# A change to a kernel

A Trainium2 kernel in raw Bass. Each change is traced through the code before it is run; then its result is given, and at the end why.

## The inputs

From the reference program:

~~~python
kernel_name = 'mk_perceiver_d2_seqx_r4_71cb23'
~~~

The reference program's inputs, by name, type and shape:

~~~text
x: float32 [2, 256, 256]
ctx_512: float32 [2, 4096, 128]
L0_xattn_Wq: float32 [256, 256]
L0_xattn_Wkv: float32 [512, 128]
L0_xattn_Wo: float32 [256, 256]
L0_attn_conv_w: float32 [256, 1, 4]
L0_attn_conv_b: float32 [256]
L0_attn_A: float32 [256, 16]
L0_attn_Bp_w: float32 [16, 256]
L0_attn_Bp_b: float32 [16]
L0_attn_Cp_w: float32 [16, 256]
L0_attn_Cp_b: float32 [16]
L0_attn_D: float32 [256]
L0_attn_gate_w: float32 [256, 256]
L0_attn_gate_b: float32 [256]
L0_attn_out_w: float32 [256, 256]
L0_attn_out_b: float32 [256]
L0_attn_ln_g: float32 [256]
L0_attn_ln_b: float32 [256]
L0_ffn_w_freq_real: float32 [256, 256]
L0_ffn_w_freq_imag: float32 [256, 256]
L0_ffn_bias: float32 [256]
L1_xattn_Wq: float32 [256, 256]
L1_xattn_bq: float32 [256]
L1_xattn_Wk: float32 [128, 256]
L1_xattn_bk: float32 [256]
L1_xattn_Wv: float32 [128, 256]
L1_xattn_bv: float32 [256]
L1_attn_wq: float32 [256, 256]
L1_attn_bq: float32 [256]
L1_attn_wk: float32 [256, 256]
L1_attn_bk: float32 [256]
L1_attn_wv: float32 [256, 256]
L1_attn_bv: float32 [256]
L1_attn_wo: float32 [256, 256]
L1_attn_bo: float32 [256]
L1_ffn_W1: float32 [8, 1024, 256]
L1_ffn_W2: float32 [8, 256, 1024]
L1_ffn_Wr: float32 [8, 256]
~~~

## The kernel

This version passes the check below. Parts that the changes do not touch are left out, as marked.

~~~python
from contextlib import ExitStack
import numpy as np
import concourse.bass as bass
from concourse import mybir
F32 = mybir.dt.float32
F32R = mybir.dt.float32r
U32 = mybir.dt.uint32
ALU = mybir.AluOpType
ACT = mybir.ActivationFunctionType
AX = mybir.AxisListType
P = 128
B, L, D = 2, 256, 256
T = B * L
NT = T // P
QT = L // P
KF = D // P
S, LAT = 4096, 128
H, DH = 16, 16
SCALE = DH ** -0.5
EPS = 1e-5
NST, TAPS = 16, 4
E, F = 8, 1024
FT = F // P
TOPU = 5
HU = H * TOPU
GH = 4
NG = B * H // GH
KT = S // P
CK = 1024
NC = S // CK
PK = 512
NPC = B * S // PK
RB = 3 * DH
RS = 2 * RB
VW = GH * (DH + 1)
UNITS = 32
MAX_STEPS = 27
TURN_STEP = 29
PRING = 4
ARENA = 11936
TURNS = {0: 1, 1: 2, 3: 3, 4: 4, 5: 5, 6: 6}
KST, VST = 16 * 2, 16
LOADQ, LOADK = 16 * 6, 16 * 3
VECS = ("L0_attn_conv_b", "L0_attn_D", "L0_attn_gate_b", "L1_xattn_bq", "L1_xattn_bk", "L1_attn_bq", "L1_attn_bk")
PACK = (("L0_attn_gate_w", D), ("L0_attn_out_w", D), ("L0_attn_Bp_w", NST), ("L0_attn_Cp_w", NST), ("L0_attn_Bp_w", NST),
        ("L0_attn_Cp_w", NST), ("L1_xattn_Wq", D), ("L1_xattn_Wk", LAT), ("L1_attn_wq", D), ("L1_attn_wk", D),
        ("L1_attn_wv", D), ("L1_attn_wo", D), ("L1_ffn_Wr", E), ("L0_attn_conv_w", TAPS), ("L0_attn_A", NST))
AS_IS = ("L1_xattn_Wq", "L0_attn_conv_w", "L0_attn_A")
ROWS = ("L0_attn_out_b", "L0_attn_ln_g", "L0_attn_ln_b", "L0_ffn_bias", "L1_xattn_bv", "L1_attn_bv", "L1_attn_bo",
        "L1_attn_bq")
def perceiver(nc, a):
    ctx = ExitStack()
    with ctx:
        def sb(name, shape, dt=F32):
            return ctx.enter_context(nc.sbuf_tensor(name, shape, dt))
        def sem(name):
            return ctx.enter_context(nc.semaphore(name))
        ps = ctx.enter_context(nc.psum_tensor("ps", [P, 8, 512], F32))
        def f32(v):
            return v.bitcast(F32)
        k_stack = sb("k_stack", [P, 2, 2, S], F32R)
        qm_stack = sb("qm_stack", [P, 2, 2, 2 * L], F32R)
        qe_stack = sb("qe_stack", [P, 2, 2, 2 * L], F32R)
        k_hi = sb("k_hi", [P, 2, 2, PK], F32R)
        k_lo = sb("k_lo", [P, 2, 2, PK], F32R)
        xn_hi = sb("xn_hi", [P, KF, T], F32R)[:, :, :]
        xn_lo = sb("xn_lo", [P, KF, T], F32R)[:, :, :]
        nm_t = sb("nm", [P, 8], F32R)
        ident_r = sb("ident_r", [P, P], F32R)
        bc_hl = sb("bc_hl", [64, T], F32R)
        sel_n = sb("sel_n", [64, 2 * NST], F32R)
        nm4 = sb("nm4", [1, L], F32R)
        ones_r = sb("ones_r", [1, P], F32R)
        q_hi = k_stack[:, 1, 0, 0:2 * T].rearrange("p (c t) -> p c t", c=2)
        q_lo = k_stack[:, 1, 0, 2 * T:4 * T].rearrange("p (c t) -> p c t", c=2)
        ident = sb("ident", [P, P])
        X = sb("X", [P, NT, D])
        xn = sb("xn", [P, NT, D])
        xnT = sb("xnT", [P, KF, T])
        stats = sb("stats", [P, NT, 6])
        mv = sb("mv", [P, NT, 2])
        minus_half = sb("minus_half", [P, NT])
        rstd = sb("rstd", [P, NT])
        w_a = sb("w_a", [P, KF, D])
        w_kv = sb("w_kv", [P, 2 * D])
        w_o = sb("w_o", [P, NG // B, D])
        w_all = sb("w_all", [P, KF, sum(n for _, n in PACK)])
        col = [0]
        def packed(*names):
            n = sum(w for _, w in names)
            v = w_all[:, :, col[0]:col[0] + n]
            col[0] += n
            return v
        w_gate, w_out, bc_w, w_q1, w_k1 = (packed(*PACK[i:j]) for i, j in ((0, 1), (1, 2), (2, 6), (6, 7), (7, 8)))
        w5 = [packed(PACK[i]) for i in range(8, 12)]
        w_r, conv_w, a_log = (packed(PACK[i]) for i in range(12, 15))
        bc_b = sb("bc_b", [64, 1])
        vecs = sb("vecs", [P, len(VECS), KF])
        a_dec = sb("a_dec", [P, KF, NST])
# ... lines 100 to 107 left out
        def carve(*shape):
            n = int(np.prod(shape))
            v = arena[:, off[0]:off[0] + n]
            off[0] += n
            assert off[0] <= ARENA, off[0]
            names = "abcd"[:len(shape)]
            if len(shape) == 1:
                return v
            return v.rearrange("p (%s) -> p %s" % (" ".join(names), " ".join(names)),
                               **{c: s for c, s in zip(names[1:], shape[1:])})
        v_grp = carve(2, KT, VW)
        probs = carve(PRING, 512)
        o_raw = carve(NG + 1, L)
        cx = carve(2, PK)
        v_stage = carve(2, NG // B, PK // P, VW)
        mxp = carve(8, NC)
        k_full = o_raw[:, 0:NG, :].rearrange("p g l -> p (g l)").rearrange("p (r k f) -> p r k f", r=2, k=2)
        off[0] = 0
        dft = carve(5, KF, D)
        wf = carve(2, KF, D)
        uf = carve(2, KF, D)
        assert off[0] <= 2 * KT * VW + PRING * 512 + (NG + 1) * L
        off[0] = 2 * KT * VW + PRING * 512 + (NG + 1) * L
        o_sum = carve(2, L)
        o_n = carve(NG, L)
        head_ones_t = sb("head_ones", [P, P])
        head_ones = head_ones_t[:, :]
# ... lines 135 to 186 left out
        w1, w2 = (carve(KF, F), w1_1), (w2_0, w2_1)
        parts6 = k_stack[:, :, :, :].rearrange("p a b k -> p (a b k)")
        def part6(i, par, n):
            lo = (4 * par + i) * KF * F
            return parts6[:, lo:lo + KF * F].rearrange("p (a b) -> p a b", a=n)
        w1_hi, w1_lo = ([part6(i, par, KF) for par in range(2)] for i in (0, 1))
        w2_hi, w2_lo = ([part6(i, par, FT) for par in range(2)] for i in (2, 3))
        stage1 = [v[:, :, :, :].rearrange("p a b k -> p (a b) k") for v in (qm_stack, qe_stack, k_hi, k_lo)]
        h_hi = [stage1[ft // 4][:, ft % 4, :] for ft in range(FT)]
        h_lo = [stage1[2 + ft // 4][:, ft % 4, :] for ft in range(FT)]
# ... lines 197 to 214 left out
        def flat6(v):
            return v.rearrange("p a b -> p (a b)")
        umask3 = sb("umask3", [HU, H, TOPU])
        umask = sb("umask", [HU, 8])
# ... lines 219 to 221 left out
        qd = nc.dram_tensor("q_parts", [2, NG, GH * DH, L], F32, kind="Internal").ap()
        kd = nc.dram_tensor("k_parts", [2, NG, GH * DH, S], F32, kind="Internal").ap()
        vd = nc.dram_tensor("v_parts", [NG, P, KT, VW], F32, kind="Internal").ap()
        sems = {}
        def s(name):
            if name not in sems:
                sems[name] = ctx.enter_context(nc.semaphore(name))
            return sems[name]
        block = ctx.enter_context(nc.Block())
        def scaled_rows(v, n):
            return v.unsqueeze(1).to_broadcast([P, n, D])
        @block.sync
        def _(sp):
# ... lines 235 to 242 left out
            def store_parts(b, nb, n, par):
                sp.wait_ge(s("kl_done"), 2 * n + 2)
                for i, part in enumerate((k_hi, k_lo)):
                    sp.dma_start(kd[i, 4 * b:4 * b + 4, :, bass.ds(nb * PK, PK)].rearrange(
                        "(c g) r k -> (g r) c k", g=2), f32(part[:, par, :, :])).then_inc(s(f"k_out{par}"), 16)
                sp.wait_ge(s("v_done"), 2 * n + 2 + 2)
                sp.dma_start(vd[4 * b:4 * b + 4, :, bass.ds(nb * 4, 4), :].rearrange("g p k v -> p g k v"),
                             v_stage[:, par, :, :, :]).then_inc(s(f"v_out{par}"), 16)
            def load_q(buf, name, g, par):
                for ab in range(2):
                    for blk, hl in enumerate((0, 0, 1)):
                        r = blk * 2 * DH + ab * DH
                        src = qd[hl, bass.ds(g, 1)].rearrange("g (r a d) q -> d (g r) a q", a=2, d=DH)[:, :, ab, :]
                        sp.dma_start(f32(buf[r:r + DH, par, :, ab * L:(ab + 1) * L]), src).then_inc(s(f"{name}{par}"), 16)
            def load_k(g, par, c):
                for blk, hl in enumerate((0, 1, 0)):
                    src = kd[hl, bass.ds(g, 1), :, c * CK:(c + 1) * CK].rearrange("g (r d) k -> d (g r) k", d=2 * DH)
                    sp.dma_start(f32(k_stack[blk * 2 * DH:(blk + 1) * 2 * DH, par, :, c * CK:(c + 1) * CK]), src
                                 ).then_inc(s(f"ks_in{par}{c}"), 16)
            def load_v(g, par):
                sp.dma_start(v_grp[:, par, :, :], vd[bass.ds(g, 1)].rearrange("g p k v -> p (g k) v")
                             ).then_inc(s(f"vs_in{par}"), 16)
            def chunk_traffic(b, nb, par, last=False):
                n = b * NPC // B + nb
                if not last:
                    sp.wait_ge(s("kv_ready"), 4 * n + 4)
                    load_ctx(n + 2, par)
                store_parts(b, nb, n, par)
            for n in range(NPC):
# ... lines 272 to 280 left out
                elif n == 3:
                    sp.wait_ge(s("q_out"), 16 * 2 * B)
                    sp.wait_ge(s("q_zero"), 1)
                    load_q(qm_stack, "qm_in", 0, 0)
                if n in (3, 5, 7, 9):
# ... lines 286 to 289 left out
                elif n == 11:
                    for p2 in range(2):
                        sp.wait_ge(s(f"v_out{p2}"), VST * (NC + 1))
                    sp.wait_ge(s("dft_done"), 1)
                    sp.wait_ge(s("q_zero"), 2)
                    load_q(qe_stack, "qe_in", 0, 0)
                    load_v(0, 0)
                elif n == 12:
# ... lines 298 to 300 left out
            for c in range(2, NC):
                load_k(1, 1, c)
            load_q(qe_stack, "qe_in", 1, 1)
            load_v(1, 1)
            for par in range(2):
                sp.wait_ge(s(f"k_out{par}"), KST * (NPC // 2 + 1))
                sp.wait_ge(s(f"v_out{par}"), VST * (NPC // 2 + 1))
            with sp.Fori(0, NG // 2 - 1) as i:
                for par in range(2):
                    g = i * 2 + par
                    sp.wait_ge(s("mx_ready"), (g + 1) * UNITS)
                    load_q(qm_stack, "qm_in", g + 2, par)
                    for c in range(NC):
                        sp.wait_ge(s("s_ready"), 2 * KT * g + 2 * (KT // NC) * (c + 1))
                        load_k(g + 2, par, c)
                    load_q(qe_stack, "qe_in", g + 2, par)
                    sp.wait_ge(s("pv_done"), KT * (g + 1) + 2)
                    load_v(g + 2, par)
# ... lines 319 to 325 left out
            def load_w1(e, par):
                sp.dma_start(w1[par].unsqueeze(1), a["w1T"][bass.ds(e, 1)].rearrange("e (c p) f -> p e c f", p=P)
                             ).then_inc(s(f"w1_in{par}"), 16)
            def load_w2(e, par):
                sp.dma_start(w2[par].unsqueeze(1), a["w2T"][bass.ds(e, 1)].rearrange("e (c p) d -> p e c d", p=P)
                             ).then_inc(s(f"w2_in{par}"), 16)
# ... lines 332 to 350 left out
            def step(ins):
                steps[0] += 1
                ins.then_inc(s("pool_step"), 1)
                pool.wait_ge(s("pool_step"), steps[0])
            def rstd_of(k):
                pool.wait_ge(s("ln_var"), k + 1)
                pool.tensor_tensor(rstd[:, :], mv[:, :, 1], minus_half[:, :], ALU.pow).then_inc(s("ln_rstd"), 1)
            def onezero(view, conds, fill=0.0):
                step(pool.memset(view, 1.0))
                for op, base, pat, mul in conds:
                    step(pool.affine_select(out=view, in_=view, compare_op=op, fill=fill, base=base,
                                            pattern=pat, channel_multiplier=mul))
# ... lines 363 to 412 left out
            def w1_low(e, par):
                pool.wait_ge(s("w1_hi_ready"), e + 1)
                pool.tensor_tensor(flat6(w1_lo[par]), flat6(w1[par]), f32(flat6(w1_hi[par])), ALU.subtract
                                   ).then_inc(s("w1_split"), 1)
            def w2_low(e, par):
                pool.wait_ge(s("w2_hi_ready"), e + 1)
                pool.tensor_tensor(flat6(w2_lo[par]), flat6(w2[par]), f32(flat6(w2_hi[par])), ALU.subtract
                                   ).then_inc(s("w2_split"), 1)
# ... lines 421 to 436 left out
            w2_low(0, 0)
            w1_low(1, 1)
            w2_low(1, 1)
            with pool.Fori(1, E // 2) as i:
                for par in range(2):
                    w1_low(2 * i + par, par)
                    w2_low(2 * i + par, par)
        @block.scalar
        def _(act):
            act.sem_inc(s("v_done"), 2)
            act.sem_inc(s("k_copied"), 2)
            act.sem_inc(s("p_ready"), 2)
            act.sem_inc(s("o_evac"), 1)
            act.sem_inc(s("hs_ready"), 4)
            act.wait_ge(s("x_in"), 16)
            act.dma_start(wf[:, :, :, :], a["freqT"].rearrange("m (c p) n -> p m c n", p=P)).then_inc(s("dft_in"), 16)
            act.dma_start(dft[:, :, :, :], a["dft"].rearrange("m (c p) n -> p m c n", p=P)).then_inc(s("dft_in"), 16)
            def xnT_0(k):
                act.wait_ge(s("ln_tr"), TURNS[k])
                act.activation(xnT[:, 0, :], ps[:, 6, :], ACT.Copy).then_inc(s("lnT_a"), 1)
            def project_out(n, par, turn, more=True):
                act.wait_ge(s(f"k_out{par}"), KST * (turn + 1))
                for k in range(2):
                    act.wait_ge(s("kv_ready"), 4 * n + k + 1)
                    act.activation(k_hi[:, par, k, :], ps[:, 4 + k, :], ACT.Copy)
                    act.activation(k_full[:, par, k, :], ps[:, 4 + k, :], ACT.Copy).then_inc(s("k_copied"), 1)
                act.wait_ge(s(f"v_out{par}"), VST * (turn + 1))
                for k in range(2):
                    act.wait_ge(s("kv_ready"), 4 * n + k + 3)
                    for kk in range(2):
                        dst = v_stage[:, par, :, 2 * k + kk, :].rearrange("p g (j v) -> p g j v", v=DH + 1)
                        src = ps[:, 6 + k, kk * D:(kk + 1) * D].rearrange("p (g j v) -> p g j v", g=4, j=GH)
                        ins = act.activation(dst[:, :, :, 0:DH], src, ACT.Copy)
                    ins.then_inc(s("v_done"), 1)
                    if k == 1 and more:
                        act.dma_start(cx[:, par, :], a["ctxT"][:, bass.ds((n + 2) * PK, PK)]
                                      ).then_inc(s(f"cx_in{par}"), 16)
            act.wait_ge(s("v_ones"), 1)
            for n in range(2):
                project_out(n, n, 0)
            act.wait_ge(s("ln_tr"), 1)
            act.activation(xnT[:, 0, :], ps[:, 2, :], ACT.Copy).then_inc(s("lnT_a"), 1)
            for c in range(KF):
                act.wait_ge(s("q_ready"), c + 1)
                act.activation(q_hi[:, c, :], ps[:, c, :], ACT.Copy).then_inc(s("q_hi_ready"), 1)
            project_out(2, 0, 1)
            act.wait_ge(s("uf_ready"), 1)
            act.activation(uf[:, :, :, :].rearrange("p a b c -> p (a b c)"),
                           ps[:, 0:2, :].rearrange("p a b -> p (a b)"), ACT.Copy).then_inc(s("uf_done"), 1)
            project_out(3, 1, 1)
            with act.Fori(1, NPC // 4 - 1) as i:
                for u4 in range(4):
                    project_out(4 * i + u4, u4 % 2, 2 * i + u4 // 2)
            for n in range(NPC - 4, NPC):
                project_out(n, n % 2, n // 2, more=n + 2 < NPC)
            act.dma_start(w_all[:, :, :], a["packed"].rearrange("(c p) n -> p c n", p=P)).then_inc(s("w_in"), 16)
            act.dma_start(w_v1[:, :], a["wv1"]).then_inc(s("w_in"), 16)
            act.dma_start(bc_b[:, :], a["bc_b"]).then_inc(s("w_in"), 16)
            act.dma_start(vecs[:, :, :], a["vecs"]).then_inc(s("w_in"), 16)
            act.dma_start(rows[:, :, :], a["rows"].unsqueeze(0).to_broadcast([P, len(ROWS), D])
                          ).then_inc(s("w_in"), 16)
            def exp_pass(g, par):
                for st in range(KT):
                    for bk in range(2):
                        act.wait_ge(s("s_ready"), 2 * KT * g + 2 * st + bk + 1)
                        act.wait_ge(s("pv_done"), KT * g + st + 1)
                        act.activation(probs[:, (2 * st + bk) % PRING, :], ps[:, 4 + bk, :], ACT.Exp,
                                       scale=SCALE).then_inc(s("p_ready"), 1)
                    if st == 2:
                        act.wait_ge(s("pv_done"), KT * g + 2)
                        act.activation(o_raw[:, bass.ds(g, 1), :], ps[:, 7 - par, 0:L].unsqueeze(1),
                                       ACT.Copy).then_inc(s("o_evac"), 1)
            act.wait_ge(s("kl_done"), 2 * NPC)
            act.wait_ge(s("pv_zero"), 1)
            with act.Fori(0, NG // 2 - 1) as i:
                for par in range(2):
                    exp_pass(2 * i + par, par)
            for par in range(2):
                exp_pass(NG - 2 + par, par)
            act.wait_ge(s("pv_done"), KT * NG + 2)
            act.activation(o_raw[:, NG, :], ps[:, 7, 0:L], ACT.Copy).then_inc(s("o_evac"), 1)
            act.wait_ge(s("w_in"), 16 * 5)
            act.activation(a_dec[:, :, :], a_log[:, :, :], ACT.Exp).then_inc(s("act_step"), 1)
            act.wait_ge(s("act_step"), 1)
            act.activation(a_dec[:, :, :], a_dec[:, :, :], ACT.Exp, scale=-1.0).then_inc(s("a_dec_ready"), 1)
            xnT_0(1)
            for c in range(KF):
                act.wait_ge(s("conv_ready"), c + 1)
                act.activation(u[:, c, :], conv[:, c, :], ACT.Silu).then_inc(s("u_ready"), 1)
            for c in range(KF):
                act.wait_ge(s("gate_mm"), c + 1)
                act.activation(gate[:, c, :], ps[:, c, :], ACT.Silu, bias=vecs[:, GB, c:c + 1]
                               ).then_inc(s("gate_ready"), 1)
            for n in range(NST):
                act.wait_ge(s("c_ready"), n + 1)
                if n >= 2:
                    act.wait_ge(s("hc_ready"), 2 * (n - 1))
                act.activation(c_bc[:, n % 2, :], ps[:, 2 + n % 2, :], ACT.Copy).then_inc(s("c_bc_ready"), 1)
            xnT_0(3)
            def w1_high(e, par, i):
                act.wait_ge(s(f"w1_in{par}"), 16 * (i + 1))
                act.activation(flat6(w1_hi[par]), flat6(w1[par]), ACT.Copy).then_inc(s("w1_hi_ready"), 1)
            def w2_high(e, par, i):
                act.wait_ge(s(f"w2_in{par}"), 16 * (i + 1))
                act.activation(flat6(w2_hi[par]), flat6(w2[par]), ACT.Copy).then_inc(s("w2_hi_ready"), 1)
            xnT_0(4)
            for c in range(KF):
                act.wait_ge(s("q1_mm"), c + 1)
                act.activation(q1T[:, c, :], ps[:, c, :], ACT.Identity, bias=vecs[:, BQ1, c:c + 1]
                               ).then_inc(s("q1_ready"), 1)
            for b in range(B):
                for un in range(8):
                    k = b * 8 + un
                    act.wait_ge(s("s4_ready"), k + 1)
                    if k >= 2:
                        act.wait_ge(s("av4_done"), k - 1)
                        act.wait_ge(s("p4_summed"), k - 1)
                    act.activation(p4[:, k % 2, :], ps[:, 4 + 2 * (k % 2):6 + 2 * (k % 2), :].rearrange(
                        "p a b -> p (a b)"), ACT.Exp).then_inc(s("p4_ready"), 1)
            xnT_0(5)
            for c in range(KF):
                act.wait_ge(s("qk5_mm"), c + 1)
                ins = act.activation(qT5[:, c, :], ps[:, c, :], ACT.Identity, bias=vecs[:, BQ5, c:c + 1])
            ins.then_inc(s("q5_ready"), 1)
            for c in range(KF):
                act.wait_ge(s("qk5_mm"), c + 3)
                ins = act.activation(kT5[:, c, :], ps[:, 2 + c, :], ACT.Identity, bias=vecs[:, BK5, c:c + 1])
            ins.then_inc(s("k5_ready"), 1)
            w1_high(0, 0, 0)
            for b in range(B):
                act.wait_ge(s("ss5_ready"), b + 1)
                act.wait_ge(s("nm5_ready"), b + 1)
                act.activation(p5[0:HU, b, :], ps[0:HU, 2 + b, 0:L], ACT.Exp, scale=SCALE, bias=c5[0:HU, b, 0:1],
                               accum_out=sum5[0:HU, b:b + 1]).then_inc(s("p5_ready"), 1)
            xnT_0(6)
            w2_high(0, 0, 0)
            act.wait_ge(s("r_ready"), 1)
            act.activation(p6.rearrange("p a b -> p (a b)"), r6.rearrange("p a b -> p (a b)"), ACT.Exp
                           ).then_inc(s("r_exp"), 1)
            def expert(e, between):
                for ft in range(FT):
                    act.wait_ge(s("hm_ready"), FT * e + ft + 1)
                    act.wait_ge(s("h_split"), FT * e + ft + 1)
                    act.activation(h_f[:, ft % 4, :], ps[:, ft % 4, :], ACT.Silu).then_inc(s("hs_ready"), 1)
                    if ft in between:
                        between[ft]()
            def w2_next(e, par, i):
                act.wait_ge(s("y_ready"), e)
                w2_high(e + 1, 1 - par, i)
# ... lines 586 to 593 left out
        def _(pe):
            def mm(out, lhsT, rhs, start=True, stop=True):
                return pe.matmul(out, lhsT, rhs, start=start, stop=stop, skip_group_check=True)
            pe.sem_inc(s("pv_done"), 2)
            def transpose_xn(k, bank=6):
                pe.wait_ge(s("ln_xn"), TURNS[k])
                for c in range(KF):
                    for j in range(NT):
                        ins = pe.transpose(ps[:, bank + c, j * P:(j + 1) * P], xn[:, j, c * P:(c + 1) * P], ident[:, :])
                ins.then_inc(s("ln_tr"), 1)
                pe.wait_ge(s("lnT_a"), TURNS[k])
                pe.wait_ge(s("lnT_d"), TURNS[k])
            def project(par, i, m):
                n = 2 * i + par
                if m == 0:
                    pe.wait_ge(s(f"cx_in{par}"), 16 * (i + 1))
                if m < 2:
                    pe.wait_ge(s("k_copied"), 2 * n + m + 1)
                    ins = mm(ps[:, 4 + m, :], w_kv[:, m * P:(m + 1) * P], cx[:, par, :])
                else:
                    pe.wait_ge(s("v_done"), 2 * n + m - 1)
                    for kk in range(2):
                        t = 2 * (m - 2) + kk
                        ins = mm(ps[:, 4 + m, kk * D:(kk + 1) * D], cx[:, par, t * P:(t + 1) * P], w_kv[:, D:2 * D])
                ins.then_inc(s("kv_ready"), 1)
            pe.wait_ge(s("wkv_in"), 16)
            for n in range(2):
                for m in range(4):
                    project(n, 0, m)
            pe.wait_ge(s("pool_step"), 3)
            transpose_xn(0, 2)
            pe.wait_ge(s("w0_in"), 16)
            for m in range(KF):
                for c in range(KF):
                    ins = mm(ps[:, m, :], w_a[:, c, m * P:(m + 1) * P], xnT[:, c, :], c == 0, c == KF - 1)
                ins.then_inc(s("q_ready"), 1)
            for m in range(4):
                project(0, 1, m)
            pe.wait_ge(s("dft_in"), 32)
            pe.wait_ge(s("q_hi_ready"), KF)
            pe.wait_ge(s("q_lo_ready"), KF)
            terms = (((0, 0), (1, 2)), ((0, 1), (1, 0)))
            for r in range(2):
                for m in range(KF):
                    n = 0
                    for wi, ti in terms[r]:
                        for c in range(KF):
                            ins = mm(ps[:, r, m * D:(m + 1) * D], wf[:, wi, c, m * P:(m + 1) * P], dft[:, ti, c, :],
                                     n == 0, n == 3)
                            n += 1
            ins.then_inc(s("uf_ready"), 1)
            for m in range(4):
                project(1, 1, m)
            pe.wait_ge(s("uf_done"), 1)
            for m in range(KF):
                n = 0
                for r in range(2):
                    for c in range(KF):
                        ins = mm(ps[:, 2, m * D:(m + 1) * D], dft[:, 3 + r, c, m * P:(m + 1) * P], uf[:, r, c, :],
                                 n == 0, n == 3)
                        n += 1
            ins.then_inc(s("m_mm"), 1)
            def max_half(g, par, k):
                un, hf = k // 2, k % 2
                c, j, qt = un // 8, (un % 8) // 2, un % 2
                if k == 0:
                    pe.wait_ge(s(f"qm_in{par}"), LOADQ * grp(g, par))
                if k % 16 == 0:
                    pe.wait_ge(s(f"ks_in{par}{c}"), LOADK * grp(g, par))
                if k == 0 and not (isinstance(g, int) and g == 0):
                    pe.wait_ge(s("nm_row"), g)
                if hf == 0:
                    pe.wait_ge(s("mx_used"), UNITS * g + un + 1)
                q0 = (j % 2) * L + qt * P
                k0 = c * CK + hf * 512
                ins = mm(ps[:, 2 * (un % 2) + hf, :], qm_stack[0:RS, par, j // 2, q0:q0 + P],
                         k_stack[0:RS, par, j // 2, k0:k0 + 512])
                if hf == 1:
                    ins.then_inc(s("mx_ready"), 1)
            def grp(g, par):
                if isinstance(g, int):
                    return g // 2 + 1
                return loads[0]
            loads = [None]
            def max_turn(g):
                pe.wait_ge(s("nm_ready"), g + 1)
                for c in range(8):
                    ins = mm(ps[0:1, c // 4, (c % 4) * P:(c % 4 + 1) * P], nm_t[:, c:c + 1], ident_r[:, :])
                ins.then_inc(s("nmt_ready"), 1)
            def scores(g, par, st, bk):
                if st == 0 and bk == 0:
                    pe.wait_ge(s(f"qe_in{par}"), LOADQ * grp(g, par))
                    pe.wait_ge(s("nm_row"), (g + 1))
                pe.wait_ge(s("p_ready"), 2 * KT * g + 2 * st + bk + 1)
                for ab in range(2):
                    ins = mm(ps[:, 4 + bk, ab * L:(ab + 1) * L],
                             k_stack[0:RS + 1, par, bk, st * P:(st + 1) * P],
                             qe_stack[0:RS + 1, par, bk, ab * L:(ab + 1) * L])
                ins.then_inc(s("s_ready"), 1)
            def values(g, par, st):
                if st == 0:
                    pe.wait_ge(s(f"vs_in{par}"), 16 * grp(g, par))
                    pe.wait_ge(s("o_evac"), g + 1)
                pe.wait_ge(s("p_ready"), 2 * KT * g + 2 * st + 4)
                for j in range(GH):
                    ins = mm(ps[32 * j:32 * j + DH + 1, 6 + par, 0:L],
                             v_grp[:, par, st, j * (DH + 1):(j + 1) * (DH + 1)],
                             probs[:, (2 * st + j // 2) % PRING, (j % 2) * L:(j % 2 + 1) * L], st == 0, st == KT - 1)
                ins.then_inc(s("pv_done"), 1)
            def halves_at(st, slot):
                return [k for k in range(2 * UNITS) if 3 * k * MAX_STEPS // (2 * UNITS) == 3 * st + slot]
            def group_pass(g, par, following, load_now, load_next):
                def max_part(st, slot):
                    if following:
                        loads[0] = load_next
                        for k in halves_at(st, slot):
                            max_half(g + 1, 1 - par, k)
                def scores_part(st, bk):
                    if st + 1 < KT:
                        loads[0] = load_now
                        scores(g, par, st + 1, bk)
                    elif following:
                        loads[0] = load_next
                        scores(g + 1, 1 - par, 0, bk)
                for st in range(KT):
                    scores_part(st, 0)
                    max_part(st, 0)
                    scores_part(st, 1)
                    max_part(st, 1)
                    if following and st == TURN_STEP:
                        max_turn(g + 1)
                    loads[0] = load_now
                    values(g, par, st)
                    max_part(st, 2)
            un = 0
            for n in range(4, NPC):
                for m in range(4):
                    project(n % 2, n // 2, m)
                    if n >= 5 and m >= 1 and un < UNITS:
                        if un == 0:
                            pe.wait_ge(s("m_ready"), 1)
                        max_half(0, 0, 2 * un)
                        max_half(0, 0, 2 * un + 1)
                        un += 1
            max_turn(0)
            pe.wait_ge(s("k_copied"), 2 * NPC + 2)
            pe.wait_ge(s("v_done"), 2 * NPC + 2)
            pe.wait_ge(s("pv_zero"), 1)
            pe.wait_ge(s("ones_rows"), 2)
            for bk in range(2):
                scores(0, 0, 0, bk)
            with pe.Fori(0, NG // 2 - 1) as i:
                group_pass(2 * i, 0, True, i + 1, i + 1)
                group_pass(2 * i + 1, 1, True, i + 1, i + 2)
            group_pass(NG - 2, 0, True, NG // 2, NG // 2)
            group_pass(NG - 1, 1, False, NG // 2, NG // 2)
            pe.wait_ge(s("o_evac"), NG + 2)
            pe.wait_ge(s("masks_ready"), 1)
            for g in range(NG):
                if g >= 2:
                    pe.wait_ge(s("o_norm"), g - 1)
                mm(ps[:, g % 2, 0:L], head_ones, o_raw[:, g + 1, :]).then_inc(s("o_sums"), 1)
            pe.wait_ge(s("wo_in"), 16 * GH)
            for j in range(NT):
                b = j // QT
                pe.wait_ge(s("o_norm"), 4 * (b + 1))
                for g in range(4):
                    ins = mm(ps[:, 2 + j // 2, (j % 2) * D:(j % 2 + 1) * D], o_n[:, 4 * b + g, (j % 2) * P:(j % 2 + 1) * P],
                             w_o[:, g, :], g == 0, g == 3)
            ins.then_inc(s("y1_ready"), 1)
            transpose_xn(1)
            pe.wait_ge(s("w_in"), 16 * 5)
            for m in range(KF):
                for c in range(KF):
                    ins = mm(ps[:, m, :], w_gate[:, c, m * P:(m + 1) * P], xnT[:, c, :], c == 0, c == KF - 1)
                ins.then_inc(s("gate_mm"), 1)
            pe.wait_ge(s("u_ready"), KF)
            for c in range(KF):
                ins = mm(ps[0:64, 2, :], bc_w[:, c, :], u[:, c, :], c == 0, c == KF - 1)
            ins.then_inc(s("bc_mm"), 1)
            pe.wait_ge(s("gate_ready"), KF)
            pe.wait_ge(s("bc_ready"), 1)
            def add_states(n):
                for c in range(KF):
                    k = KF * n + c
                    pe.wait_ge(s("hc_ready"), k + 1)
                    mm(ps[:, 4 + c, :], ident[:, :], hc[:, k % 4, :], n == 0, n == NST - 1).then_inc(s("hc_used"), 1)
            for n in range(NST):
                if n >= 2:
                    pe.wait_ge(s("b_used"), n - 1)
                mm(ps[:, n % 2, :], sel_n[:, n:n + 1].to_broadcast([64, P]), bc_hl[:, :]).then_inc(s("b_ready"), 1)
                if n >= 2:
# ... lines 786 to 818 left out
            for b in range(B):
                pe.wait_ge(s("c4_in"), 32 * (b + 1))
                for un in range(8):
                    k = b * 8 + un
                    qt, c = un // 4, un % 4
                    if k >= 2:
                        pe.wait_ge(s("mx4_used"), k - 1)
                    if b and un < 2:
                        pe.wait_ge(s("p4_ready"), 8 * b)
                    for hf in range(2):
# ... lines 829 to 836 left out
                def scores4(un):
                    k = b * 8 + un
                    if un >= 2:
                        pe.wait_ge(s("p4_ready"), k - 1)
                    for t in range(4):
                        kt = 4 * un + t
                        o = ps[:, 4 + 2 * (k % 2) + t // 2, (t % 2) * L:(t % 2 + 1) * L]
                        mm(o, ctxT[:, kt * P:(kt + 1) * P], qpT[:, b * L:(b + 1) * L], True, False)
                        ins = mm(o, ones_r[:, :], nm4[:, :], False, True)
                    ins.then_inc(s("s4_ready"), 1)
                def values4(un):
                    k = b * 8 + un
                    pe.wait_ge(s("p4_ready"), k + 1)
                    for t in range(4):
                        kt = 4 * un + t
                        ins = mm(ps[:, 0, 0:L], ctxN[:, kt, :], p4[:, k % 2, t * L:(t + 1) * L], kt == 0, kt == KT - 1)
                    ins.then_inc(s("av4_done"), 1)
# ... lines 854 to 945 left out
            with pe.Fori(0, E // 2) as i:
                for par in range(2):
# ... lines 948 to 959 left out
                    for ft in range(FT):
                        pe.wait_ge(s("h_split"), FT * e + ft + 1 + 4)
                        for j in range(NT):
                            n = 0
                            for v, w in ((h_hi, w2_hi), (h_hi, w2_lo), (h_lo, w2_hi)):
                                ins = mm(ps[:, 4 + j, 0:D], v[ft][:, j * P:(j + 1) * P], w[par][:, ft, :],
                                         ft == 0 and n == 0, ft == FT - 1 and n == 2)
                                n += 1
                    ins.then_inc(s("y_ready"), 1)
        @block.vector
        def _(dve):
            steps = [0]
            def step(ins):
                steps[0] += 1
                ins.then_inc(s("dve_step"), 1)
                dve.wait_ge(s("dve_step"), steps[0])
            dve.sem_inc(s("mx_used"), 2)
            dve.sem_inc(s("y_used"), NT)
            dve.sem_inc(s("h_split"), 4)
            def tiles(bank):
                return ps[:, bank:bank + 2, :].rearrange("p a (b d) -> p (a b) d", d=D)
            def layernorm(k, src, transposed=True):
                for j in range(NT):
                    ins = dve.bn_stats(stats[:, j, :], src[:, j, :])
                step(ins)
                for j in range(NT):
                    ins = dve.bn_aggr(mv[:, j, :], stats[:, j, :])
                step(ins)
                dve.tensor_scalar(mv[:, :, 1], mv[:, :, 1], EPS, None, ALU.add).then_inc(s("ln_var"), 1)
                dve.wait_ge(s("ln_rstd"), k + 1)
                for j in range(NT):
                    ins = dve.tensor_scalar(xn[:, j, :], src[:, j, :], mv[:, j, 0:1], rstd[:, j:j + 1],
                                            ALU.subtract, ALU.mult)
                if not transposed:
                    step(ins)
                    return
                ins.then_inc(s("ln_xn"), 1)
            def xnT_1(k):
                dve.wait_ge(s("ln_tr"), TURNS[k])
                dve.tensor_copy(xnT[:, 1, :], ps[:, 7, :]).then_inc(s("lnT_d"), 1)
            dve.memset(v_stage, 1.0).then_inc(s("v_ones"), 1)
            dve.wait_ge(s("x_in"), 16)
            layernorm(0, X)
            dve.memset(f32(qm_stack[:, :, :, :]), 0.0).then_inc(s("q_zero"), 1)
            dve.wait_ge(s("ln_tr"), 1)
            dve.tensor_copy(xnT[:, 1, :], ps[:, 3, :]).then_inc(s("lnT_d"), 1)
            for c in range(KF):
                dve.wait_ge(s("q_hi_ready"), c + 1)
                dve.tensor_tensor(q_lo[:, c, :], ps[:, c, :], f32(q_hi[:, c, :]), ALU.subtract
                                  ).then_inc(s("q_lo_ready"), 1)
            dve.memset(f32(qe_stack[:, :, :, :]), 0.0).then_inc(s("q_zero"), 1)
            dve.memset(w_o[:, :, :], 0.0).then_inc(s("wo_zero"), 1)
            dve.memset(f32(k_stack[RS:RS + 1, 0, :, :]), 1.0).then_inc(s("ones_rows"), 1)
            dve.wait_ge(s("q_out"), 16 * 2 * B)
            dve.memset(f32(k_stack[RS:RS + 1, 1, :, :]), 1.0).then_inc(s("ones_rows"), 1)
            dve.wait_ge(s("m_mm"), 1)
            dve.tensor_copy(m_dft[:, :, :].rearrange("p a b -> p (a b)"), ps[:, 2, :]).then_inc(s("m_ready"), 1)
            dve.wait_ge(s("m_ready"), 1)
            dve.sem_inc(s("dft_done"), 1)
            def max_pass(g, par):
                for un in range(UNITS):
                    c, j, qt = un // 8, (un % 8) // 2, un % 2
                    dve.wait_ge(s("mx_ready"), UNITS * g + un + 1)
                    dve.tensor_reduce(mxp[:, 2 * j + qt, c:c + 1],
                                      ps[:, 2 * (un % 2):2 * (un % 2) + 2, :].rearrange("p a b -> p (a b)"),
                                      AX.X, ALU.max).then_inc(s("mx_used"), 1)
                dve.wait_ge(s("mx_used"), UNITS * (g + 1) + 2)
                dve.tensor_reduce(nm_t[:, :], mxp, AX.X, ALU.max, negate=True).then_inc(s("nm_ready"), 1)
                dve.wait_ge(s("nmt_ready"), g + 1)
                dve.tensor_copy(qe_stack[RS:RS + 1, par, :, :], ps[0:1, 0:2, :]).then_inc(s("nm_row"), 1)
            dve.wait_ge(s("q_zero"), 2)
            max_pass(0, 0)
            dve.wait_ge(s("v_done"), 2 * NPC + 2)
            dve.memset(ps[:, 6:8, 0:L], 0.0).then_inc(s("pv_zero"), 1)
            with dve.Fori(0, NG // 2 - 1) as i:
                for par in range(2):
                    max_pass(2 * i + par + 1, 1 - par)
            max_pass(NG - 1, 1)
            for g in range(NG):
                dve.wait_ge(s("o_sums"), g + 1)
                step(dve.reciprocal(o_sum[:, g % 2, :], ps[:, g % 2, 0:L]))
                dve.tensor_tensor(o_n[:, g, :], o_raw[:, g + 1, :], o_sum[:, g % 2, :], ALU.mult
                                  ).then_inc(s("o_norm"), 1)
            dve.wait_ge(s("y1_ready"), 1)
            step(dve.tensor_tensor(X[:, :, :], X[:, :, :], tiles(2), ALU.add))
            layernorm(1, X)
            for c in range(KF):
                step(dve.memset(xpad[:, c, :, 0:TAPS - 1], 0.0))
            dve.wait_ge(s("ln_tr"), 2)
            xnT_1(1)
            dve.wait_ge(s("lnT_d"), 2)
            dve.wait_ge(s("lnT_a"), 2)
            dve.wait_ge(s("w_in"), 16 * 5)
            for c in range(KF):
                step(dve.tensor_copy(xpad[:, c, :, TAPS - 1:], xnT[:, c, :].rearrange("p (b l) -> p b l", b=B)))
                cv = conv[:, c, :].rearrange("p (b l) -> p b l", b=B)
                step(dve.tensor_scalar(cv, xpad[:, c, :, 0:L], conv_w[:, c, 0:1], vecs[:, CB, c:c + 1],
                                       ALU.mult, ALU.add))
                for t in range(1, TAPS):
                    ins = dve.scalar_tensor_tensor(cv, xpad[:, c, :, t:t + L], conv_w[:, c, t:t + 1], cv,
                                                   ALU.mult, ALU.add)
                    if t < TAPS - 1:
                        step(ins)
                ins.then_inc(s("conv_ready"), 1)
            dve.wait_ge(s("bc_mm"), 1)
            step(dve.tensor_scalar(bcf[0:64, :], ps[0:64, 2, :], bc_b[:, 0:1], None, ALU.add))
            step(dve.tensor_copy(bc_hl[:, :], bcf[0:64, :]))
            dve.tensor_tensor(bc_hl[32:64, :], bcf[32:64, :], f32(bc_hl[32:64, :]), ALU.subtract
                              ).then_inc(s("bc_ready"), 1)
            dve.wait_ge(s("u_ready"), KF)
            dve.wait_ge(s("a_dec_ready"), 1)
            k = 0
            for n in range(NST):
                dve.wait_ge(s("b_ready"), n + 1)
                if n >= 2:
                    dve.wait_ge(s("h_ready"), KF * (n - 1))
                for c in range(KF):
                    ins = dve.tensor_tensor(b_in[:, 2 * (n % 2) + c, :], u[:, c, :], ps[:, n % 2, :], ALU.mult)
                    if c == KF - 1:
                        ins.then_inc(s("b_used"), 1)
                dve.wait_ge(s("b_used"), n + 1)
                for c in range(KF):
                    if k >= 4:
                        dve.wait_ge(s("hc_ready"), k - 3)
                    for b in range(B):
                        ins = dve.tensor_tensor_scan(h_st[:, k % 4, b * L:(b + 1) * L],
                                                     a_dec[:, c, n:n + 1].to_broadcast([P, L]),
                                                     b_in[:, 2 * (n % 2) + c, b * L:(b + 1) * L], 0.0, ALU.mult, ALU.add)
                    ins.then_inc(s("h_ready"), 1)
                    k += 1
            dve.wait_ge(s("h_ready"), k)
# ... lines 1091 to 1104 left out
            def add_rows(i):
                step(dve.tensor_tensor(X[:, :, :], X[:, :, :], scaled_rows(rows[:, i, :], NT), ALU.add))
# ... lines 1107 to 1255 left out
_LAYOUT = {
# ... lines 1257 to 1266 left out
def dft_tables():
    k = np.arange(D)
    w = 2 * np.pi * ((k[:, None] * k[None, :]) % D) / D
    c, sn = np.cos(w), np.sin(w)
    return np.stack([c, sn, -sn, c / D, sn / D]).astype(np.float32)
def kernel(**inputs):
    import concourse.bacc as _bacc
# ... lines 1274 to 1288 left out
    for name, v in arrays.items():
        a[name[3:]] = nc.dram_tensor(name, v.shape, mybir.dt.from_np(v.dtype), kind="ExternalInput").ap()
    a["out"] = nc.dram_tensor("out", (T, D), F32, kind="ExternalOutput").ap()
    perceiver(nc, a)
    r = _run(nc, [arrays], core_ids=[0])
    return r.results[0]["out"].reshape(B, L, D)
~~~

## The check

Each version is built for the chip and then run in the instruction-level simulator with its race detector on. The run must end, and the outputs must be finite and agree with the reference within bounds. A version can fail by a data race, a semaphore race, a deadlock, NaN or inf, wrong values, a read of memory that it has not written, or a refusal by the build. The simulator fills memory that was never written with NaN and refuses most reads of bytes that still belong to an earlier tile. The race detector takes semaphore waits and drains, with what follows from them, as order. Queue order serves between TensorE's matmuls and transposes, except in the row-tile case below; on another engine it does not order a compute instruction's write after an earlier compute instruction's read, whatever the distance. It also counts as data races, when nothing orders them, two engines on one PSUM bank and 32-partition quadrant, reads included; two matmuls from different row tiles of one tiling mode into one bank and quadrant; and two Pool instructions in which different Q7 cores both read or both write the same 16 partitions, the cores being counted from each operand's start partition. A wait on an engine's compute instruction covers its earlier compute instructions. Most reads of SBUF or PSUM bytes last written under another tensor's name are refused, padding included.

## Change 1, to the kernel above

~~~diff
--- before.py
+++ after.py
@@ -34,8 +34,8 @@
 RS = 2 * RB
 VW = GH * (DH + 1)
 UNITS = 32
-MAX_STEPS = 27
-TURN_STEP = 29
+MAX_SLOTS = 86
+TURN_SLOT = 29, 2
 PRING = 4
 ARENA = 11936
 TURNS = {0: 1, 1: 2, 3: 3, 4: 4, 5: 5, 6: 6}
@@ -495,24 +495,31 @@
             act.dma_start(vecs[:, :, :], a["vecs"]).then_inc(s("w_in"), 16)
             act.dma_start(rows[:, :, :], a["rows"].unsqueeze(0).to_broadcast([P, len(ROWS), D])
                           ).then_inc(s("w_in"), 16)
-            def exp_pass(g, par):
+            def max_row(g, par):
+                act.wait_ge(s("nmt_ready"), g + 1)
+                act.activation(qe_stack[RS:RS + 1, par, 1, :], ps[0:1, 1, :], ACT.Copy).then_inc(s("nm_row_b"), 1)
+            def exp_pass(g, par, following=True):
                 for st in range(KT):
                     for bk in range(2):
                         act.wait_ge(s("s_ready"), 2 * KT * g + 2 * st + bk + 1)
                         act.wait_ge(s("pv_done"), KT * g + st + 1)
                         act.activation(probs[:, (2 * st + bk) % PRING, :], ps[:, 4 + bk, :], ACT.Exp,
                                        scale=SCALE).then_inc(s("p_ready"), 1)
+                    if st == TURN_SLOT[0] and following:
+                        max_row(g + 1, 1 - par)
                     if st == 2:
                         act.wait_ge(s("pv_done"), KT * g + 2)
                         act.activation(o_raw[:, bass.ds(g, 1), :], ps[:, 7 - par, 0:L].unsqueeze(1),
                                        ACT.Copy).then_inc(s("o_evac"), 1)
+            act.wait_ge(s("q_zero"), 2)
+            max_row(0, 0)
             act.wait_ge(s("kl_done"), 2 * NPC)
             act.wait_ge(s("pv_zero"), 1)
             with act.Fori(0, NG // 2 - 1) as i:
                 for par in range(2):
                     exp_pass(2 * i + par, par)
             for par in range(2):
-                exp_pass(NG - 2 + par, par)
+                exp_pass(NG - 2 + par, par, par == 0)
             act.wait_ge(s("pv_done"), KT * NG + 2)
             act.activation(o_raw[:, NG, :], ps[:, 7, 0:L], ACT.Copy).then_inc(s("o_evac"), 1)
             act.wait_ge(s("w_in"), 16 * 5)
@@ -662,6 +669,7 @@
                     pe.wait_ge(s(f"ks_in{par}{c}"), LOADK * grp(g, par))
                 if k == 0 and not (isinstance(g, int) and g == 0):
                     pe.wait_ge(s("nm_row"), g)
+                    pe.wait_ge(s("nm_row_b"), g)
                 if hf == 0:
                     pe.wait_ge(s("mx_used"), UNITS * g + un + 1)
                 q0 = (j % 2) * L + qt * P
@@ -684,12 +692,11 @@
                 if st == 0 and bk == 0:
                     pe.wait_ge(s(f"qe_in{par}"), LOADQ * grp(g, par))
                     pe.wait_ge(s("nm_row"), (g + 1))
+                if st == 0 and bk == 1:
+                    pe.wait_ge(s("nm_row_b"), g + 1)
                 pe.wait_ge(s("p_ready"), 2 * KT * g + 2 * st + bk + 1)
-                for ab in range(2):
-                    ins = mm(ps[:, 4 + bk, ab * L:(ab + 1) * L],
-                             k_stack[0:RS + 1, par, bk, st * P:(st + 1) * P],
-                             qe_stack[0:RS + 1, par, bk, ab * L:(ab + 1) * L])
-                ins.then_inc(s("s_ready"), 1)
+                mm(ps[:, 4 + bk, :], k_stack[0:RS + 1, par, bk, st * P:(st + 1) * P], qe_stack[0:RS + 1, par, bk, :]
+                   ).then_inc(s("s_ready"), 1)
             def values(g, par, st):
                 if st == 0:
                     pe.wait_ge(s(f"vs_in{par}"), 16 * grp(g, par))
@@ -701,13 +708,15 @@
                              probs[:, (2 * st + j // 2) % PRING, (j % 2) * L:(j % 2 + 1) * L], st == 0, st == KT - 1)
                 ins.then_inc(s("pv_done"), 1)
             def halves_at(st, slot):
-                return [k for k in range(2 * UNITS) if 3 * k * MAX_STEPS // (2 * UNITS) == 3 * st + slot]
+                return [k for k in range(2 * UNITS) if k * MAX_SLOTS // (2 * UNITS) == 3 * st + slot]
             def group_pass(g, par, following, load_now, load_next):
                 def max_part(st, slot):
                     if following:
                         loads[0] = load_next
                         for k in halves_at(st, slot):
                             max_half(g + 1, 1 - par, k)
+                        if (st, slot) == TURN_SLOT:
+                            max_turn(g + 1)
                 def scores_part(st, bk):
                     if st + 1 < KT:
                         loads[0] = load_now
@@ -720,8 +729,6 @@
                     max_part(st, 0)
                     scores_part(st, 1)
                     max_part(st, 1)
-                    if following and st == TURN_STEP:
-                        max_turn(g + 1)
                     loads[0] = load_now
                     values(g, par, st)
                     max_part(st, 2)
@@ -1026,7 +1033,7 @@
                 dve.wait_ge(s("mx_used"), UNITS * (g + 1) + 2)
                 dve.tensor_reduce(nm_t[:, :], mxp, AX.X, ALU.max, negate=True).then_inc(s("nm_ready"), 1)
                 dve.wait_ge(s("nmt_ready"), g + 1)
-                dve.tensor_copy(qe_stack[RS:RS + 1, par, :, :], ps[0:1, 0:2, :]).then_inc(s("nm_row"), 1)
+                dve.tensor_copy(qe_stack[RS:RS + 1, par, 0, :], ps[0:1, 0, :]).then_inc(s("nm_row"), 1)
             dve.wait_ge(s("q_zero"), 2)
             max_pass(0, 0)
             dve.wait_ge(s("v_done"), 2 * NPC + 2)
~~~

### Trace

1. The diff, hunk by hunk.
 - Constants: `MAX_STEPS` and `TURN_STEP` go; `MAX_SLOTS = 86` and `TURN_SLOT = 29, 2` come.
 - Scalar: new `max_row` copies `ps[0:1, 1, :]` (bank 1) to `qe_stack[RS:RS + 1, par, 1, :]` and increments the new `nm_row_b`. It is called once before the loop and at st 29 of each pass with `following`.
 - Tensor, `max_half`: a second wait, on `nm_row_b`.
 - Tensor, `scores`: a wait for bk 1, and one 512-column matmul in place of two of 256.
 - Tensor, `halves_at`/`max_part`: new spread of halves; `max_turn` moves to slot 2.
 - Vector: the copy shrinks to bank 0 and qe index 0.

2. Spread of halves. The test is `k * MAX_SLOTS // (2 * UNITS) == 3 * st + slot`. With UNITS 32, k=0 gives 0 and k=32 gives 2752//64=43 (st 14, slot 1). k=63 gives 5418//64=84 (st 28, slot 0). Each k has one slot in 0..84, all below 96, and k rises with the slot. TURN_SLOT is 3*29+2=89, after slot 84. All 64 halves therefore precede `max_turn(g + 1)` in TensorE's program. No name of the removed constants remains in the printed code.

3. Can the turn's new place deadlock? At st=29 PE issues `scores(st 30, bk)`, which waits `p_ready >= 64g+60+bk+1`. With the initial 2 from ACT, that needs the exponent of st 29, bk. Then `values(29)` waits `64g+62`, which is both exponents of st 29. Only then comes `max_turn(g+1)`, which waits `nm_ready >= g+2`.
 ACT runs both exponents of st 29 before `max_row(g + 1, 1 - par)`. Those need `s_ready 64g+58+bk+1`, issued by PE at st 28, and `pv_done 32g+30`, which with the initial 2 means values through st 27. Both are available. ACT then blocks on `nmt_ready >= g+2`.
 PE needs nothing more from ACT to reach `max_turn`, and DVE's `max_pass(g+1)`, up to its `nm_ready` increment, needs only `mx_ready` and its own increments. The cycle is absent. PE's next demand is at st 30: `p_ready 64g+63`, the exponent of st 30. ACT produces it after `max_row`, which `nmt_ready` has already released.

4. First trip. ACT: `act.wait_ge(s("q_zero"), 2)`, then `max_row(0, 0)` waits `nmt_ready >= 1`. PE reaches `max_turn(0)` after all `project` calls, whose `k_copied` and `v_done` come from `project_out` calls that ACT has already issued. `max_turn(0)` precedes PE's `pv_zero` wait, while DVE sets `pv_zero` only after `max_pass(0, 0)`, which waits for `nmt_ready` and not for ACT's row. ACT's later waits on `kl_done` and `pv_zero` stand behind. No circle forms here.

5. Last trip. ACT: `exp_pass(NG - 2 + par, par, par == 0)`, so group 6 makes row 7 and group 7 makes none. PE: group 6 has following True, group 7 False. DVE's last is `max_pass(NG - 1, 1)`. Turns are 1+6+1=8, and rows on ACT and DVE are 8 each. Inside the Fori g runs 0..5 and rows 1..6. The counts agree, with parity `1 - par` for row g+1 throughout.

6. Is bank 1 overwritten under ACT's read? After the turn, the next PE write to banks 0 and 1 is `max_half(g+2, ·, 0)`, which waits `nm_row` and `nm_row_b` at its group number. For group number G the wait is `>= G`, meaning rows 0..G-1 are read. The turn just issued was for G-1, so both readers are covered. Unit 1 and later follow on the same queue.
 DVE's next read of banks 0:2 waits `mx_ready`, which is after that wait. ACT on bank 1 and DVE on bank 0 at once are different banks, which the Trainium skill on PSUM reports as clean.
 After group 7, PE writes `ps[:, g % 2, 0:L]`. Its `scores(7, ·, 0, ·)` had already waited on both row counts at 8. No conflict remains.

7. Does the turn overwrite banks still being reduced? `max_turn` waits `nm_ready`, and DVE's negating reduce is issued after `mx_used >= UNITS*(g+1)+2`, which is all units. Closed by that line. `nm_t` is rewritten only after DVE waits `nmt_ready`.

8. qe row 96, RS = 2*48 = 96. The former DVE copy covered both indices. c//4 chooses the bank, and c = 2j+qt, so bank 0 holds j 0 and 1 and bank 1 holds j 2 and 3. These match qe index j//2 as used by `qm_stack[..., j // 2, ...]`. Index 0 goes to DVE and index 1 to ACT, so nothing is left unwritten.
 Reads: `scores(g, par, 0, 0)` reads index 0 after `nm_row >= g+1`, and bk 1 reads index 1 after `nm_row_b >= g+1`. Later st values follow by the order of waits on PE.

9. Write after read on that row. Row g+1 goes to parity 1-par, last read by scores of group g-1. ACT waits `nmt_ready g+2`, an increment by PE after those matmuls; it has also waited on group g's `s_ready`. A wait on PE's later matmul covers the earlier ones. The initial memset of `qe_stack` is covered for ACT by `q_zero >= 2`. DMA `load_q` writes rows `r:r + DH`, at most 80+16=96 exclusive, so row 96 is untouched by it.

10. Deadlock on the new score wait: at st 31 of group g, `scores(g+1, ·, 0, 1)` waits `nm_row_b >= g+2`. ACT did that row after exponent 29, before exponents 30 and 31. The wait is satisfied by work that does not depend on this matmul.

11. Legality of the merged matmul. Output is `ps[:, 4 + bk, :]`, 512 fp32 = 2 KiB, one bank; the Trainium skill on TensorE allows 128×512 moving. Moving is 97 partitions by 512 contiguous, stationary 97 by 128. `max_half` already streams 512 columns of the same dtype. `start=True` per matmul is right since nothing accumulates, and the columns land as ab*L before. `s_ready` still rises once per (st, bk), so SP's `load_k` thresholds hold.

12. Legality of the ACT copy: input PSUM partition 0, [1,512] fp32; output SBUF partition 96, [1,512] F32R. Both start on quadrants, and ScalarE reads PSUM. ACT already writes F32R in `k_hi`. The values are the same -max row, common to all keys of a query, so the softmax is unaffected by any small rounding.

13. Neighbours on ACT: `max_row` sits between exponents and, at st 2, far from `o_evac`; it shares no bytes with `probs`. `nm_row_b` has one incrementing engine, so its waits have one source. One more semaphore is taken; the total cannot be formed because parts are left out.

14. Weighing: no fault was found on any wait, bank or count. The riskiest new access is ACT's read of bank 1 beside PE's next maxima, closed by `pe.wait_ge(s("nm_row_b"), g)` in `max_half`. A pass is expected, with residual risk in unseen lines.

Verdict before the run: it passes the check (chance of passing: 90 in 100).

### Result

The version passed the check.

## Why change 1 passed

A near version failed with a data race:

~~~text
RaceCondition: Single-core race (core 0)
READ(qe_stack) without proper synchronization with prior op WRITE(qe_stack) which is Activation instruction #154, but this READ is only synchronized with Activation instructions through #148.
Prior Instruction I-1057 : ACT Activation wait:S[nmt_ready]>=1 out=[dt.float32r@qe_stack_set+197120:[[2048, 1], [1, 512]]] in=[dt.float32@ps_set+512:[[4096, 1], [1, 512]], 0, 1, 0] func=ActivationFunctionType.Copy  update:S[nm_row_b]++1
[cut]
~~~

From that version to this one:

~~~diff
--- before.py
+++ after.py
@@ -693,4 +693,6 @@
                     pe.wait_ge(s(f"qe_in{par}"), LOADQ * grp(g, par))
                     pe.wait_ge(s("nm_row"), (g + 1))
+                if st == 0 and bk == 1:
+                    pe.wait_ge(s("nm_row_b"), g + 1)
                 pe.wait_ge(s("p_ready"), 2 * KT * g + 2 * st + bk + 1)
                 mm(ps[:, 4 + bk, :], k_stack[0:RS + 1, par, bk, st * P:(st + 1) * P], qe_stack[0:RS + 1, par, bk, :]
~~~

The easiest place to break was the split turn row. The vector engine used to copy both indices under `nm_row`. Now Scalar writes index 1, and the vector count proves nothing about it.

The guard is `pe.wait_ge(s("nm_row_b"), g + 1)` under `if st == 0 and bk == 1`, ahead of the matmul that reads `qe_stack[0:RS + 1, par, bk, :]`. The near version lacks those two lines.

Its message names the write: Activation `wait:S[nmt_ready]>=1`, output offset 197120 = 96*2048 + 512, which is row `RS`, par 0, index 1. That is `max_row(0, 0)`. The message does not print the reader's instruction; likely it is `scores(0, 0, 0, 1)`.

There `p_ready` must reach only 0 + 0 + 1 + 1 = 2, and `act.sem_inc(s("p_ready"), 2)` already gives that. So the read was ordered only after earlier Activation work, through #148, not #154.

In later groups, `p_ready` at 64(g+1)+2 covers all exponents of the previous group, hence the `max_row` before the last of them. By the code, only group 0 was open (not run).

The rule is the check's and the message's: a wait or a drain, with what follows from them, must cover another engine's writing instruction. The printed version has it.

On a chip. No chip run of this version is shown, and a pass in the simulator leaves that open.

The trace in hindsight. Step 8 decided it: index 0 is read after `nm_row`, and index 1 "after `nm_row_b >= g+1`", which is the line the near version lacked. 

Recounted: k=63 gives 5418//64 = 84, before slot 89; `scores(st 30, bk)` needs `64g+60+bk+1`; rows are 1+6+1 = 8.

Step 14 names the wait in `max_half` as closing the riskiest access. That one guards bank 1, while the near run failed on the row in `qe_stack`, which steps 8 and 10 treat.

The pass settles the doubts on deadlock, the merged matmul and bank 1 in the simulator. It also settles the semaphore total, which step 13 left open because of left-out parts.

To carry over. When a change hands part of a shared buffer's write to another engine under a new semaphore, check that each first read of that part waits on it. Include the first trip, where a ring semaphore that is incremented in advance orders nothing.
